# A change to a kernel

A Trainium2 kernel in Tile for eight cores. Each change is traced through the code before it is run; then its result is given, and at the end why.

## The inputs

From the reference program:

~~~python
kernel_name = 'mk_flamingo_gated_d1_seqx_r4_cf25af'
~~~

The reference program's inputs, by name, type and shape, before any split over the cores:

~~~text
x: bfloat16 [16, 512, 256]
ctx_512: bfloat16 [16, 1601, 128]
g_xattn: bfloat16 [1]
g_ffn: bfloat16 [1]
L0_xattn_Wk: bfloat16 [256, 256]
L0_xattn_bk: bfloat16 [256]
L0_xattn_Wq: bfloat16 [256, 256]
L0_xattn_bq: bfloat16 [256]
L0_xattn_Wv: bfloat16 [256, 256]
L0_xattn_bv: bfloat16 [256]
L0_xattn_Wck: bfloat16 [128, 256]
L0_xattn_bck: bfloat16 [256]
L0_xattn_Wcq: bfloat16 [256, 256]
L0_xattn_bcq: bfloat16 [256]
L0_xattn_Wcv: bfloat16 [128, 256]
L0_xattn_bcv: bfloat16 [256]
L0_xattn_Wp: bfloat16 [256, 256]
L0_xattn_bp: bfloat16 [256]
L0_ffn_Wg: bfloat16 [256, 32]
L0_ffn_W1: bfloat16 [32, 256, 128]
L0_ffn_W2: bfloat16 [32, 128, 256]
L0_ffn_W3: bfloat16 [32, 256, 128]
L0_ffn_Ws1: bfloat16 [256, 256]
L0_ffn_Ws2: bfloat16 [256, 256]
L0_ffn_Ws3: bfloat16 [256, 256]
~~~

## The kernel

This version passes the check below.

~~~python
import concourse.bass as bass
import concourse.tile as tile
from concourse import mybir
from concourse.masks import make_identity
from concourse.kernels.custom_comms.mesh import tile_mesh_alltoall_device
F32 = mybir.dt.float32
BF = mybir.dt.bfloat16
I32 = mybir.dt.int32
AF = mybir.ActivationFunctionType
OP = mybir.AluOpType
AX = mybir.AxisListType
PSUM = bass.MemoryType.PSUM
DRAM = bass.MemoryType.DRAM
ET = mybir.EngineType
T, D, NKC, CC, H, E, HID = 512, 256, 1601, 128, 16, 32, 128
NKT = 13
REM = NKC - 12 * 128
TINY = 2.0**-43
BLOCKS = [(0, 0, 256), (0, 256, 256), (1, 0, 256), (1, 256, 128), (1, 384, 128)]
GROUPS = [list(range(8))]
def input_shard_spec():
    return {}
class Unit:
    def __init__(self, gen, now):
        self.gen, self.done = gen, False
        self.now = now
        self.step(now)
    def step(self, now):
        try:
            self.cost, d = next(self.gen)
            self.ready = now + d
        except StopIteration:
            self.done = True
def kernel(tc, ins, outs):
    nc = tc.nc
    V, S, G, PE = nc.vector, nc.scalar, nc.gpsimd, nc.tensor
    out = outs[0]
    pid = nc.partition_id()
    with (
        tc.tile_pool(name="const", bufs=1) as cp,
        tc.tile_pool(name="work", bufs=2) as wk,
        tc.tile_pool(name="probs", bufs=6) as pp,
        tc.tile_pool(name="dram", bufs=5, space=DRAM) as dp,
        tc.tile_pool(name="psS", bufs=3, space=PSUM) as psS,
        tc.tile_pool(name="psA", bufs=1, space=PSUM) as psA,
        tc.tile_pool(name="psM", bufs=1, space=PSUM) as psM,
        tc.manual_schedule(engines={ET.PE, ET.Activation}),
    ):
        wide = [True, 0]
        def misc(dt=F32):
            if wide[0]:
                wide[1] += 1
                if wide[1] % 4:
                    t = psS.tile([128, 1024] if dt == F32 else [128, 2048], dt, name="S", tag="S")
                    return t[:, 0 : 512 if dt == F32 else 1024]
            return psM.tile([128, 512] if dt == F32 else [128, 1024], dt, name="m", tag="m")[:]
        xt, cx = [], []
        for b in range(2):
            t = cp.tile([128, 4, D], BF, name=f"x{b}")
            xt.append(t)
            c = cp.tile([128, NKT, CC], BF, name=f"ctx{b}")
            V.memset(c[:, 12, :], 0.0)
            cx.append(c)
        def load_batch(b):
            src = ins["x"][bass.ds(pid * 2 + b, 1)].rearrange("o (t p) d -> p (o t) d", p=128)
            nc.sync.dma_start(out=xt[b][:], in_=src)
            cs = ins["ctx_512"][bass.ds(pid * 2 + b, 1)]
            nc.sync.dma_start(out=cx[b][:, 0:12, :], in_=cs[:, 0:1536, :].rearrange("o (t p) d -> p (o t) d", p=128))
            nc.sync.dma_start(out=cx[b][0:REM, 12, :], in_=cs[:, 1536:NKC, :].rearrange("o p d -> p (o d)"))
        wraw = {}
        def load_w(nm, q):
            w = ins["L0_xattn_" + nm]
            t = cp.tile([128, w.shape[0] // 128, D], BF, name=nm + "r")
            q.dma_start(out=t[:], in_=w.rearrange("(p c) f -> p c f", p=128))
            wraw[nm] = t
        for nm in ("Wq", "Wk", "Wv"):
            load_w(nm, S)
        load_batch(0)
        for nm in ("Wcq", "Wck", "Wcv"):
            load_w(nm, S)
        brow = cp.tile([6, D], BF, name="brow")
        for i, nm in enumerate(("bq", "bk", "bcq", "bck", "bv", "bcv")):
            S.dma_start(out=brow[i : i + 1, :], in_=ins["L0_xattn_" + nm].rearrange("(o f) -> o f", o=1))
        wp = cp.tile([128, 2, D], BF, name="wp")
        nc.sync.dma_start(out=wp[:], in_=ins["L0_xattn_Wp"].rearrange("(c p) f -> p c f", p=128))
        V.tensor_scalar(wp[:], wp[:], TINY, None, op0=OP.mult)
        bpb = cp.tile([128, D], BF, name="bpb")
        nc.sync.dma_start(out=bpb[:], in_=ins["L0_xattn_bp"].rearrange("(o f) -> o f", o=1).broadcast_to([128, D]))
        gx = cp.tile([128, 2], BF, name="gx")
        nc.sync.dma_start(out=gx[:, 0:1], in_=ins["g_xattn"].rearrange("(o f) -> o f", o=1).broadcast_to([128, 1]))
        nc.sync.dma_start(out=gx[:, 1:2], in_=ins["g_ffn"].rearrange("(o f) -> o f", o=1).broadcast_to([128, 1]))
        wg = cp.tile([128, 2, E], BF, name="wg")
        nc.sync.dma_start(out=wg[:], in_=ins["L0_ffn_Wg"].rearrange("(p c) e -> p c e", p=128))
        load_batch(1)
        w1 = cp.tile([128, E + 2, 2, HID], BF, name="w1")
        w3 = cp.tile([128, E + 2, 2, HID], BF, name="w3")
        w2 = cp.tile([128, E + 2, D], BF, name="w2")
        for s in range(2):
            nc.sync.dma_start(out=w1[:, E + s], in_=ins["L0_ffn_Ws1"][:, s * 128 : s * 128 + 128].rearrange("(p c) h -> p c h", p=128))
            nc.sync.dma_start(out=w3[:, E + s], in_=ins["L0_ffn_Ws3"][:, s * 128 : s * 128 + 128].rearrange("(p c) h -> p c h", p=128))
            nc.sync.dma_start(out=w2[:, E + s], in_=ins["L0_ffn_Ws2"][s * 128 : s * 128 + 128, :])
        for e0 in range(0, E, 8):
            nc.sync.dma_start(out=w1[:, e0 : e0 + 8].rearrange("p e c h -> p e (c h)"), in_=ins["L0_ffn_W1"][e0 : e0 + 8].rearrange("e (p c) h -> p e (c h)", p=128))
            nc.sync.dma_start(out=w3[:, e0 : e0 + 8].rearrange("p e c h -> p e (c h)"), in_=ins["L0_ffn_W3"][e0 : e0 + 8].rearrange("e (p c) h -> p e (c h)", p=128))
            nc.sync.dma_start(out=w2[:, e0 : e0 + 8], in_=ins["L0_ffn_W2"][e0 : e0 + 8].rearrange("e h d -> h e d"))
        ident = cp.tile([128, 128], BF, name="ident")
        make_identity(nc, ident[:])
        tri = cp.tile([128, 2, 128], BF, name="tri")
        G.memset(tri[:], 1.0)
        G.affine_select(out=tri[:], in_=tri[:], pattern=[[0, 2], [1, 128]], compare_op=OP.is_ge, fill=0.0, base=0, channel_multiplier=-1)
        tg = cp.tile([128, 2], F32, name="tg")
        S.activation(tg[:], gx[:], AF.Tanh)
        bpg = cp.tile([128, D], F32, name="bpg")
        G.tensor_scalar(bpg[:], bpb[:], tg[:, 0:1], None, op0=OP.mult)
        bias = cp.tile([128, 2, 6], F32, name="bias")
        for g in range(2):
            mt = misc(BF)
            PE.transpose(mt[:, 0:6], brow[:, g * 128 : (g + 1) * 128], ident[0:6, 0:6])
            V.tensor_copy(bias[:, g, :], mt[:, 0:6])
        bvs = cp.tile([128, 2], F32, name="bvs")
        V.tensor_tensor(bvs[:], bias[:, :, 4], bias[:, :, 5], op=OP.add)
        V.tensor_scalar(bvs[:], bvs[:], 1.0 / TINY, None, op0=OP.mult)
        half = cp.tile([128, 2], F32, name="half")
        hr = cp.tile([128, 4, 2, 16], BF, name="hr")
        G.memset(hr[:], 0.0)
        G.memset(hr[:, :, 0, :], 1.0)
        mt = misc(BF)
        PE.transpose(mt[:, 0:128], hr[:].rearrange("p j s d -> p (j s d)"), ident[:])
        V.tensor_copy(half[:, 0:1], mt[:, 0:1])
        V.tensor_scalar(half[:, 1:2], half[:, 0:1], -1.0, 1.0, op0=OP.mult, op1=OP.add)
        def rsqrt(var, n, nm):
            v = wk.tile([128, n], F32, name="rsv" + nm)
            V.tensor_scalar(v[:], var, 1e-5, None, op0=OP.add)
            ti = wk.tile([128, n], I32, name="rsi" + nm)
            V.tensor_scalar(ti[:], v[:].bitcast(I32), 1, None, op0=OP.logical_shift_right)
            y = wk.tile([128, n], F32, name="rsy" + nm)
            V.tensor_scalar(y[:].bitcast(I32), ti[:], -1.0, float(0x5F3759DF), op0=OP.mult, op1=OP.add)
            a = wk.tile([128, n], F32, name="rsa" + nm)
            for _ in range(4):
                V.tensor_tensor(a[:], y[:], y[:], op=OP.mult)
                V.tensor_tensor(a[:], a[:], v[:], op=OP.mult)
                V.tensor_scalar(a[:], a[:], -0.5, 1.5, op0=OP.mult, op1=OP.add)
                V.tensor_tensor(y[:], y[:], a[:], op=OP.mult)
            return y
        def layernorm(src, n, nm):
            mv = wk.tile([128, n, 2], F32, name="mv" + nm)
            for t in range(n):
                st = wk.tile([128, 6], F32, name="st" + nm)
                V.bn_stats(st[:], src(t))
                V.bn_aggr(mv[:, t, :], st[:])
            r = rsqrt(mv[:, :, 1], n, nm)
            xn = wk.tile([128, n, D], BF, name="xn" + nm, bufs=1)
            for t in range(n):
                V.tensor_scalar(xn[:, t, :], src(t), mv[:, t, 0:1], r[:, t : t + 1], op0=OP.subtract, op1=OP.mult)
            return xn
        kT, kcT, vS, vC, qT, qcT = {}, {}, {}, {}, {}, {}
        done = set()
        def project(b):
            xn = layernorm(lambda t: xt[b][:, t, :], 4, "a")
            xT = wk.tile([128, 2, T], BF, name="xT", bufs=1)
            kT[b] = cp.tile([128, 2, T], BF, name=f"kT{b}")
            qT[b] = cp.tile([128, 4, T], BF, name=f"qT{b}")
            qcT[b] = cp.tile([128, 4, T], BF, name=f"qcT{b}")
            kcT[b] = cp.tile([128, 2, NKT * 128], BF, name=f"kcT{b}")
            vS[b] = cp.tile([128, 4, H, 17], BF, name=f"vS{b}")
            vC[b] = cp.tile([128, NKT, H, 17], BF, name=f"vC{b}")
            G.memset(vS[b][:, :, :, 16:17], TINY)
            G.memset(vC[b][:, 0:12, :, 16:17], TINY)
            G.memset(vC[b][:, 12, :, 16:17], 0.0)
            G.memset(vC[b][0:REM, 12, :, 16:17], TINY)
            yield 560, 6000
            mt = misc(BF)
            mv_ = mt.rearrange("p (c t) -> p c t", c=2)
            for t in range(4):
                for c in range(2):
                    PE.transpose(mv_[:, c, t * 128 : (t + 1) * 128], xn[:, t, :].rearrange("p (d c) -> p c d", c=2)[:, c, :], ident[:])
            V.tensor_copy(xT[:], mv_)
            yield 540, 1200
            def proj(nm, g):
                mt = misc()
                for c in range(2):
                    PE.matmul(mt, wraw[nm][:, c, g * 128 : (g + 1) * 128], xT[:, c, :], start=(c == 0), stop=(c == 1))
                return mt
            def qp(dst, nm, bi, g):
                mt = proj(nm, g)
                for s_ in range(2):
                    V.tensor_scalar(dst[:, 2 * g + s_, :], mt, bias[:, g, bi : bi + 1], half[:, s_ : s_ + 1], op0=OP.add, op1=OP.mult)
                done.add((nm, b, g))
            def kp(g):
                mt = proj("Wk", g)
                V.tensor_scalar(kT[b][:, g, :], mt, bias[:, g, 1:2], None, op0=OP.add)
                done.add(("Wk", b, g))
            ctxT = wk.tile([128, NKT * 128], BF, name="ctxT", bufs=1)
            def cT(k0):
                n = min(4, NKT - k0)
                mt = misc(BF)
                for k in range(n):
                    PE.transpose(mt[:, k * 128 : (k + 1) * 128], cx[b][:, k0 + k, :], ident[:])
                V.tensor_copy(ctxT[:, k0 * 128 : (k0 + n) * 128], mt[:, 0 : n * 128])
            def kc(g, k0):
                n = min(4, NKT - k0)
                mt = misc()
                PE.matmul(mt[:, 0 : n * 128], wraw["Wck"][:, 0, g * 128 : (g + 1) * 128], ctxT[:, k0 * 128 : (k0 + n) * 128], start=True, stop=True)
                V.tensor_scalar(kcT[b][:, g, k0 * 128 : (k0 + n) * 128], mt[:, 0 : n * 128], bias[:, g, 3:4], None, op0=OP.add)
                for k in range(k0, k0 + n):
                    done.add(("Wck", b, g, k))
            def vc(k0):
                n = min(2, NKT - k0)
                mt = misc()
                for k in range(n):
                    PE.matmul(mt[:, k * 256 : k * 256 + 256], ctxT[:, (k0 + k) * 128 : (k0 + k + 1) * 128], wraw["Wcv"][:, 0, :], start=True, stop=True)
                V.tensor_copy(vC[b][:, k0 : k0 + n, :, 0:16].rearrange("p t h d -> p (t h) d"), mt[:, 0 : n * 256].rearrange("p (th d) -> p th d", d=16))
                for k in range(k0, k0 + n):
                    done.add(("Wcv", b, k))
            qp(qT[b], "Wq", 0, 0)
            yield 540, 1500
            kp(0)
            yield 280, 1000
            cT(0)
            yield 540, 800
            qp(qcT[b], "Wcq", 2, 0)
            yield 280, 1500
            kc(0, 0)
            for t2 in range(2):
                yield 540, 1000
                mt = misc()
                for t in range(2):
                    for c in range(2):
                        PE.matmul(mt[:, t * 256 : t * 256 + 256], xT[:, c, (t2 * 2 + t) * 128 : (t2 * 2 + t + 1) * 128], wraw["Wv"][:, c, :], start=(c == 0), stop=(c == 1))
                V.tensor_copy(vS[b][:, t2 * 2 : t2 * 2 + 2, :, 0:16].rearrange("p t h d -> p (t h) d"), mt.rearrange("p (th d) -> p th d", d=16))
                done.add(("Wv", b, t2 * 2))
                done.add(("Wv", b, t2 * 2 + 1))
            for k0 in range(0, NKT, 4):
                if k0:
                    yield 280, 1000
                    cT(k0)
                    yield 280, 800
                    kc(0, k0)
                for k in range(k0, min(NKT, k0 + 4), 2):
                    yield 280, 1000
                    vc(k)
            yield 540, 1000
            qp(qT[b], "Wq", 0, 1)
            yield 540, 1500
            kp(1)
            yield 540, 1000
            qp(qcT[b], "Wcq", 2, 1)
            for k0 in range(0, NKT, 4):
                yield 280, 1000
                kc(1, k0)
        now = [0.0]
        units = []
        proj_units = {}
        def add_unit(gen):
            u = Unit(gen, now[0])
            units.append(u)
            return u
        def run_units(budget, span):
            end = now[0] + span
            while True:
                for u in units:
                    if not u.done and u.ready <= now[0] and u.cost <= budget:
                        budget -= u.cost
                        u.step(now[0] + 600)
                        break
                else:
                    break
            now[0] = end
            units[:] = [u for u in units if not u.done]
        def need(key):
            u = proj_units[key[1]]
            while key not in done:
                u.step(now[0])
                now[0] += 600
        steps, cur, w = [], [], 0
        for bi, (b, q0, Q) in enumerate(BLOCKS):
            for g in range(4):
                segs = [(0, kt, max(0, kt * 128 - q0)) for kt in range((q0 + Q) // 128)] + [(1, kt, 0) for kt in range(NKT)]
                for si, (sc, kt, lo) in enumerate(segs):
                    last = si == len(segs) - 1
                    while lo < Q:
                        n = min(Q - lo, 512 - w)
                        dg = sc == 0 and q0 + lo == kt * 128
                        cur.append((bi, g, sc, kt, lo, n, w, dg, last and lo + n == Q, si == 0 and lo == 0))
                        w += n
                        lo += n
                        if w == 512:
                            steps.append(cur)
                            cur, w = [], 0
        if cur:
            steps.append(cur)
        yqs = {}
        x2s = {}
        def normalise(bi, g, acc):
            b, q0, Q = BLOCKS[bi]
            n = Q // 128
            if g == 0:
                yqs[bi] = wk.tile([128, n, D], BF, name=f"yq{n}")
            rc = wk.tile([128, 2, 2, 4], F32, name="rc")
            V.reciprocal(rc[:, 0:n], acc[:, 0:n, :, :, 16])
            ty = wk.tile([128, 2, 2, 4, 16], F32, name="ty")
            V.tensor_tensor(ty[:, 0:n].rearrange("p a b c d -> p (a b c) d"), acc[:, 0:n, :, :, 0:16].rearrange("p a b c d -> p (a b c) d"), rc[:, 0:n].rearrange("p a b c -> p (a b c)").unsqueeze(2).broadcast_to([128, n * 8, 16]), op=OP.mult)
            for t in range(n):
                dst = yqs[bi][:, t, :].rearrange("p (g r s d) -> p g s r d", g=2, r=4, s=2)[:, g // 2, g % 2]
                V.tensor_tensor(dst, ty[:, t, 0], ty[:, t, 1], op=OP.add)
            if g == 3:
                add_unit(post(bi))
        def emit_S(st):
            sp = [psS.tile([128, 1024], F32, name="S", tag="S")[:].rearrange("p (h q) -> p h q", h=2) for _ in range(2)]
            for bi, g, sc, kt, lo, n, off, dg, last, first in st:
                b, q0, Q = BLOCKS[bi]
                need(("Wq" if sc == 0 else "Wcq", b, g // 2))
                need(("Wk", b, g // 2) if sc == 0 else ("Wck", b, g // 2, kt))
            for bi, g, sc, kt, lo, n, off, dg, last, first in st:
                b, q0, Q = BLOCKS[bi]
                kk, qq = (kT, qT) if sc == 0 else (kcT, qcT)
                for j in range(4):
                    r = 32 * j
                    PE.matmul(sp[j // 2][:, j % 2, off : off + n], kk[b][r : r + 32, g // 2, kt * 128 : (kt + 1) * 128], qq[b][r : r + 32, g, q0 + lo : q0 + lo + n], start=True, stop=True)
            return sp
        def emit_exp(st, sp):
            W = st[-1][6] + st[-1][5]
            Ps = []
            for hp in range(2):
                P = pp.tile([128, 2, 512], BF, name="P")
                Ps.append(P)
                S.activation(P[:, :, 0:W], sp[hp][:, :, 0:W], AF.Exp, scale=0.25)
            for s in st:
                if s[7]:
                    for P in Ps:
                        G.tensor_tensor(P[:, :, s[6] : s[6] + 128], P[:, :, s[6] : s[6] + 128], tri[:], op=OP.mult)
            return Ps
        avq = []
        accs = {}
        def emit_AV():
            while avq:
                (bi, g, sc, kt, lo, n, off, dg, last, first), Ps = avq.pop(0)
                b, q0, Q = BLOCKS[bi]
                need(("Wv" if sc == 0 else "Wcv", b, kt))
                if first:
                    accs[0] = psA.tile([128, 2, 2, 4, 17], F32, name="acc")
                vv = vS if sc == 0 else vC
                for i in range(n // 128):
                    for j in range(4):
                        PE.matmul(accs[0][:, lo // 128 + i, sc, j, :], Ps[j // 2][:, j % 2, off + i * 128 : off + (i + 1) * 128], vv[b][:, kt, 8 * (g // 2) + 2 * j + g % 2, :], start=(first and i == 0 and j == 0), stop=(last and i == n // 128 - 1), skip_group_check=True)
                if last:
                    normalise(bi, g, accs[0])
                    return
        macc = cp.tile([128, E], F32, name="macc")
        G.memset(macc[:], 0.0)
        def post(bi):
            b, q0, Q = BLOCKS[bi]
            n = Q // 128
            yq = yqs[bi]
            xb = wk.tile([128, n, D], F32, name=f"xb{n}")
            for t in range(n):
                G.tensor_tensor(xb[:, t, :], xt[b][:, q0 // 128 + t, :], bpg[:], op=OP.add)
            yield 80 * 2 * n, 1200
            yT = wk.tile([128, 2, Q], BF, name=f"yT{n}")
            mt = misc(BF)
            for t in range(n):
                for c in range(2):
                    PE.transpose(mt[:, c * Q + t * 128 : c * Q + (t + 1) * 128], yq[:, t, c * 128 : (c + 1) * 128], ident[:])
            for c in range(2):
                V.tensor_scalar(yT[:, c, :], mt[:, c * Q : (c + 1) * Q], bvs[:, c : c + 1], None, op0=OP.add)
            yield 280 * n, 1000
            x2 = cp.tile([128, n, D], F32, name=f"x2_{bi}")
            mt = misc()
            for t in range(n):
                for c in range(2):
                    PE.matmul(mt[:, t * D : (t + 1) * D], yT[:, c, t * 128 : (t + 1) * 128], wp[:, c, :], start=(c == 0), stop=(c == 1))
            V.scalar_tensor_tensor(x2[:], mt[:, 0 : n * D].rearrange("p (t d) -> p t d", d=D), tg[:, 0:1], xb[:], op0=OP.mult, op1=OP.add)
            xn = layernorm(lambda t: x2[:, t, :], n, f"f{n}")
            yield 80 * 2 * n, 5500
            xT2 = cp.tile([128, 2, Q], BF, name=f"xT2_{bi}")
            mt = misc(BF)
            for t in range(n):
                for c in range(2):
                    PE.transpose(mt[:, c * Q + t * 128 : c * Q + (t + 1) * 128], xn[:, t, :].rearrange("p (d c) -> p c d", c=2)[:, c, :], ident[:])
            V.tensor_copy(xT2[:], mt[:, 0 : 2 * Q].rearrange("p (c q) -> p c q", c=2))
            yield 60 * n, 900
            mt = misc()
            for t in range(n):
                for c in range(2):
                    PE.matmul(mt[:, t * E : (t + 1) * E], xT2[:, c, t * 128 : (t + 1) * 128], wg[:, c, :], start=(c == 0), stop=(c == 1))
            lg = wk.tile([128, n, E], F32, name=f"lg{n}")
            V.tensor_copy(lg[:], mt[:, 0 : n * E].rearrange("p (t e) -> p t e", e=E))
            mx = wk.tile([128, n, 8], F32, name=f"mx{n}")
            ng = wk.tile([128, n], F32, name=f"ng{n}")
            for t in range(n):
                V.max(mx[:, t, :], lg[:, t, :])
            V.tensor_scalar(ng[:], mx[:, :, 0], -1.0, None, op0=OP.mult)
            yield 0, 1500
            ex = wk.tile([128, n, E], F32, name=f"ex{n}")
            sm = wk.tile([128, n], F32, name=f"sm{n}")
            for t in range(n):
                S.activation(ex[:, t, :], lg[:, t, :], AF.Exp, bias=ng[:, t : t + 1], accum_out=sm[:, t : t + 1])
            wv = wk.tile([128, n, E], BF, name=f"wv{n}")
            rs = wk.tile([128, n], F32, name=f"rs{n}")
            V.reciprocal(rs[:], sm[:])
            for t in range(n):
                V.tensor_copy(mx[:, t, 4:8], mx[:, t, 0:1].broadcast_to([128, 4]))
                rp = wk.tile([128, E], F32, name="rp")
                V.match_replace(rp[:], mx[:, t, :], lg[:, t, :], 3.0e38)
                mk = wk.tile([128, E], F32, name="mk")
                V.tensor_tensor(mk[:], rp[:], lg[:, t, :], op=OP.not_equal)
                G.tensor_tensor(macc[:], macc[:], mk[:], op=OP.add)
                V.scalar_tensor_tensor(wv[:, t, :], ex[:, t, :], rs[:, t : t + 1], mk[:], op0=OP.mult, op1=OP.mult)
            yield 80 * n, 3000
            wT = wk.tile([E, Q], BF, name=f"wT{n}")
            mw = misc(BF)
            for t in range(n):
                PE.transpose(mw[0:E, t * 128 : (t + 1) * 128], wv[:, t, :], ident[:])
            V.tensor_copy(wT[:], mw[0:E, 0:Q])
            wd = dp.tile([E, Q], BF, name=f"wd{bi}", bufs=1)
            nc.sync.dma_start(out=wd[:], in_=wT[:])
            x2s[bi] = (x2, xT2, wd)
        def ffn(bi):
            b, q0, Q = BLOCKS[bi]
            x2, xT2, wd = x2s[bi]
            n = Q // 128
            wbt = wk.tile([128, E * 256], BF, name="wb", bufs=1)
            wb = wbt[:, 0 : E * Q].rearrange("p (e q) -> p e q", e=E)
            nc.sync.dma_start(out=wbt[:, 0 : E * Q], in_=wd[:].rearrange("(o e) q -> o (e q)", o=1).broadcast_to([128, E * Q]))
            y = psA.tile([128, 2, D], F32, name="y", tag="acc")
            order = [E, E + 1] + list(range(E))
            for i, e in enumerate(order):
                h = misc()
                for k, w in enumerate((w1, w3)):
                    for c in range(2):
                        PE.matmul(h[:, k * 256 : k * 256 + Q], w[:, e, c, :], xT2[:, c, :], start=(c == 0), stop=(c == 1))
                th = wk.tile([128, Q], BF, name=f"th{n}", bufs=3)
                S.activation(th[:], h[:, 0:Q], AF.Tanh, scale=0.5)
                u = wk.tile([128, Q], BF, name=f"u{n}", bufs=3)
                V.scalar_tensor_tensor(u[:], th[:], 1.0, h[:, 0:Q], op0=OP.add, op1=OP.mult)
                v = wk.tile([128, Q], BF, name=f"v{n}", bufs=3)
                V.scalar_tensor_tensor(v[:], u[:], 0.5, h[:, 256 : 256 + Q], op0=OP.mult, op1=OP.mult)
                if e < E:
                    gm = wk.tile([128, Q], BF, name=f"g{n}", bufs=3)
                    G.tensor_tensor(gm[:], v[:], wb[:, e, :], op=OP.mult)
                else:
                    gm = v
                for t in range(n):
                    PE.matmul(y[:, t, :], gm[:, t * 128 : (t + 1) * 128], w2[:, e, :], start=(i == 0 and t == 0), stop=(i == E + 1), skip_group_check=True)
            send(bi, y)
        sndt = cp.tile([128, 8 * 256], BF, name="snd")
        G.memset(sndt[:], 0.0)
        def send(bi, y):
            b, q0, Q = BLOCKS[bi]
            x2 = x2s[bi][0]
            n = Q // 128
            snd = sndt[:].rearrange("p (r f) -> p r f", r=8)
            for t in range(n):
                rcvt = wk.tile([128, 8 * 256], BF, name="rcv", bufs=1)
                rcv = rcvt[:].rearrange("p (r f) -> p r f", r=8)
                V.scalar_tensor_tensor(snd[:, 0, :], y[:, t, :], tg[:, 1:2], x2[:, t, :], op0=OP.mult, op1=OP.add)
                tile_mesh_alltoall_device(tc, rcv, snd, replica_groups=GROUPS)
                nc.sync.dma_start(out=out.rearrange("(r b) q d -> b q r d", b=2)[b, q0 + t * 128 : q0 + (t + 1) * 128], in_=rcv)
        proj_units[0] = Unit(project(0), 0.0)
        sp = emit_S(steps[0])
        Ps = emit_exp(steps[0], sp)
        add_unit(proj_units[0].gen and iter(()))
        units.append(proj_units[0])
        wide[0] = False
        for i in range(len(steps)):
            prev = (steps[i], Ps)
            if i + 1 < len(steps):
                if any(BLOCKS[s[0]][0] == 1 for s in steps[i + 1]) and 1 not in proj_units:
                    proj_units[1] = add_unit(project(1))
                sp = emit_S(steps[i + 1])
            emit_AV()
            avq += [(s, Ps) for s in steps[i]]
            if proj_units[0].done and 1 not in proj_units:
                proj_units[1] = add_unit(project(1))
            run_units(800, 1808)
            if i + 1 < len(steps):
                Ps = emit_exp(steps[i + 1], sp)
        while avq:
            emit_AV()
        wide[0] = True
        while units:
            u = units[0]
            if u.done:
                units.pop(0)
            else:
                u.step(now[0])
        for bi in range(len(BLOCKS)):
            ffn(bi)
~~~

## The check

Each version is built for the chip and then run in the instruction-level simulator with its race detector on. The run must end, and the outputs must be finite and agree with the reference within bounds. A version can fail by a data race, a semaphore race, a deadlock, NaN or inf, wrong values, a read of memory that it has not written, or a refusal by the build. The simulator fills memory that was never written with NaN and refuses most reads of bytes that still belong to an earlier tile. Tile gives a tile its slot at its first write; tiles of one tag take their slots in the order in which the code first writes them, while other ready work may be reordered; a deadlock over slots is found when the kernel is built.

## Change 1, to the kernel above

~~~diff
--- before.py
+++ after.py
@@ -44,7 +44,7 @@
         tc.tile_pool(name="psS", bufs=3, space=PSUM) as psS,
         tc.tile_pool(name="psA", bufs=1, space=PSUM) as psA,
         tc.tile_pool(name="psM", bufs=1, space=PSUM) as psM,
-        tc.manual_schedule(engines={ET.PE, ET.Activation}),
+        tc.manual_schedule(engines={ET.PE, ET.Activation, ET.DVE}),
     ):
         wide = [True, 0]
         def misc(dt=F32):
@@ -63,9 +63,11 @@
             cx.append(c)
         def load_batch(b):
             src = ins["x"][bass.ds(pid * 2 + b, 1)].rearrange("o (t p) d -> p (o t) d", p=128)
-            nc.sync.dma_start(out=xt[b][:], in_=src)
+            nc.sync.dma_start(out=xt[b][:, 0:2], in_=src[:, 0:2])
+            nc.sync.dma_start(out=xt[b][:, 2:4], in_=src[:, 2:4])
             cs = ins["ctx_512"][bass.ds(pid * 2 + b, 1)]
-            nc.sync.dma_start(out=cx[b][:, 0:12, :], in_=cs[:, 0:1536, :].rearrange("o (t p) d -> p (o t) d", p=128))
+            for k0, k1 in ((0, 4), (4, 12)):
+                nc.sync.dma_start(out=cx[b][:, k0:k1, :], in_=cs[:, k0 * 128 : k1 * 128, :].rearrange("o (t p) d -> p (o t) d", p=128))
             nc.sync.dma_start(out=cx[b][0:REM, 12, :], in_=cs[:, 1536:NKC, :].rearrange("o p d -> p (o d)"))
         wraw = {}
         def load_w(nm, q):
@@ -73,14 +75,15 @@
             t = cp.tile([128, w.shape[0] // 128, D], BF, name=nm + "r")
             q.dma_start(out=t[:], in_=w.rearrange("(p c) f -> p c f", p=128))
             wraw[nm] = t
-        for nm in ("Wq", "Wk", "Wv"):
+        warm = cp.tile([128, 1], F32, name="warm")
+        V.memset(warm[:], 0.0)
+        S.activation(warm[:], warm[:], AF.Exp)
+        for nm in ("Wq", "Wk", "Wcq", "Wck", "Wv", "Wcv"):
             load_w(nm, S)
         load_batch(0)
-        for nm in ("Wcq", "Wck", "Wcv"):
-            load_w(nm, S)
         brow = cp.tile([6, D], BF, name="brow")
         for i, nm in enumerate(("bq", "bk", "bcq", "bck", "bv", "bcv")):
-            S.dma_start(out=brow[i : i + 1, :], in_=ins["L0_xattn_" + nm].rearrange("(o f) -> o f", o=1))
+            nc.sync.dma_start(out=brow[i : i + 1, :], in_=ins["L0_xattn_" + nm].rearrange("(o f) -> o f", o=1))
         wp = cp.tile([128, 2, D], BF, name="wp")
         nc.sync.dma_start(out=wp[:], in_=ins["L0_xattn_Wp"].rearrange("(c p) f -> p c f", p=128))
         V.tensor_scalar(wp[:], wp[:], TINY, None, op0=OP.mult)
@@ -111,7 +114,6 @@
         tg = cp.tile([128, 2], F32, name="tg")
         S.activation(tg[:], gx[:], AF.Tanh)
         bpg = cp.tile([128, D], F32, name="bpg")
-        G.tensor_scalar(bpg[:], bpb[:], tg[:, 0:1], None, op0=OP.mult)
         bias = cp.tile([128, 2, 6], F32, name="bias")
         for g in range(2):
             mt = misc(BF)
@@ -128,35 +130,30 @@
         PE.transpose(mt[:, 0:128], hr[:].rearrange("p j s d -> p (j s d)"), ident[:])
         V.tensor_copy(half[:, 0:1], mt[:, 0:1])
         V.tensor_scalar(half[:, 1:2], half[:, 0:1], -1.0, 1.0, op0=OP.mult, op1=OP.add)
-        def rsqrt(var, n, nm):
-            v = wk.tile([128, n], F32, name="rsv" + nm)
-            V.tensor_scalar(v[:], var, 1e-5, None, op0=OP.add)
-            ti = wk.tile([128, n], I32, name="rsi" + nm)
-            V.tensor_scalar(ti[:], v[:].bitcast(I32), 1, None, op0=OP.logical_shift_right)
-            y = wk.tile([128, n], F32, name="rsy" + nm)
-            V.tensor_scalar(y[:].bitcast(I32), ti[:], -1.0, float(0x5F3759DF), op0=OP.mult, op1=OP.add)
-            a = wk.tile([128, n], F32, name="rsa" + nm)
-            for _ in range(4):
-                V.tensor_tensor(a[:], y[:], y[:], op=OP.mult)
-                V.tensor_tensor(a[:], a[:], v[:], op=OP.mult)
-                V.tensor_scalar(a[:], a[:], -0.5, 1.5, op0=OP.mult, op1=OP.add)
-                V.tensor_tensor(y[:], y[:], a[:], op=OP.mult)
-            return y
-        def layernorm(src, n, nm):
-            mv = wk.tile([128, n, 2], F32, name="mv" + nm)
-            for t in range(n):
-                st = wk.tile([128, 6], F32, name="st" + nm)
-                V.bn_stats(st[:], src(t))
-                V.bn_aggr(mv[:, t, :], st[:])
-            r = rsqrt(mv[:, :, 1], n, nm)
-            xn = wk.tile([128, n, D], BF, name="xn" + nm, bufs=1)
-            for t in range(n):
-                V.tensor_scalar(xn[:, t, :], src(t), mv[:, t, 0:1], r[:, t : t + 1], op0=OP.subtract, op1=OP.mult)
-            return xn
+        def ln_stats(src, mv, t):
+            st = wk.tile([128, 6], F32, name="st", bufs=4)
+            V.bn_stats(st[:], src)
+            V.bn_aggr(mv[:, t, :], st[:])
+        def rsqrt_start(mv, n):
+            v = wk.tile([128, 4], F32, name="rsv")
+            V.tensor_scalar(v[:, 0:n], mv[:, 0:n, 1], 1e-5, None, op0=OP.add)
+            y = wk.tile([128, 4], F32, name="rsy")
+            V.tensor_scalar(y[:, 0:n].bitcast(I32), v[:, 0:n].bitcast(I32), 1, None, op0=OP.logical_shift_right)
+            V.tensor_scalar(y[:, 0:n].bitcast(I32), y[:, 0:n].bitcast(I32), -1.0, float(0x5F3759DF), op0=OP.mult, op1=OP.add)
+            return v, y
+        def rsqrt_newton(v, y, n, times=1):
+            a = wk.tile([128, 4], F32, name="rsa")
+            for _ in range(times):
+                V.tensor_tensor(a[:, 0:n], y[:, 0:n], y[:, 0:n], op=OP.mult)
+                V.scalar_tensor_tensor(a[:, 0:n], a[:, 0:n], -0.5, v[:, 0:n], op0=OP.mult, op1=OP.mult)
+                V.scalar_tensor_tensor(y[:, 0:n], a[:, 0:n], 1.5, y[:, 0:n], op0=OP.add, op1=OP.mult)
+        def ln_apply(dst, src, mv, y, t):
+            V.tensor_scalar(dst, src, mv[:, t, 0:1], y[:, t : t + 1], op0=OP.subtract, op1=OP.mult)
         kT, kcT, vS, vC, qT, qcT = {}, {}, {}, {}, {}, {}
         done = set()
         def project(b):
-            xn = layernorm(lambda t: xt[b][:, t, :], 4, "a")
+            mv = cp.tile([128, 4, 2], F32, name=f"mv{b}")
+            xn = wk.tile([128, 4, D], BF, name="xna", bufs=1)
             xT = wk.tile([128, 2, T], BF, name="xT", bufs=1)
             kT[b] = cp.tile([128, 2, T], BF, name=f"kT{b}")
             qT[b] = cp.tile([128, 4, T], BF, name=f"qT{b}")
@@ -168,28 +165,35 @@
             G.memset(vC[b][:, 0:12, :, 16:17], TINY)
             G.memset(vC[b][:, 12, :, 16:17], 0.0)
             G.memset(vC[b][0:REM, 12, :, 16:17], TINY)
-            yield 560, 6000
-            mt = misc(BF)
-            mv_ = mt.rearrange("p (c t) -> p c t", c=2)
-            for t in range(4):
-                for c in range(2):
-                    PE.transpose(mv_[:, c, t * 128 : (t + 1) * 128], xn[:, t, :].rearrange("p (d c) -> p c d", c=2)[:, c, :], ident[:])
-            V.tensor_copy(xT[:], mv_)
-            yield 540, 1200
-            def proj(nm, g):
+            def evac(on_act, dst, src, bi):
+                if on_act:
+                    S.activation(dst, src, AF.Identity, bias=bi)
+                else:
+                    V.tensor_scalar(dst, src, bi, None, op0=OP.add)
+            def proj(nm, g, lo, hi):
                 mt = misc()
                 for c in range(2):
-                    PE.matmul(mt, wraw[nm][:, c, g * 128 : (g + 1) * 128], xT[:, c, :], start=(c == 0), stop=(c == 1))
-                return mt
-            def qp(dst, nm, bi, g):
-                mt = proj(nm, g)
+                    PE.matmul(mt[:, 0 : hi - lo], wraw[nm][:, c, g * 128 : (g + 1) * 128], xT[:, c, lo:hi], start=(c == 0), stop=(c == 1))
+                return mt[:, 0 : hi - lo]
+            def qp(dst, nm, bi, g, lo=0, hi=T):
+                mt = proj(nm, g, lo, hi)
                 for s_ in range(2):
-                    V.tensor_scalar(dst[:, 2 * g + s_, :], mt, bias[:, g, bi : bi + 1], half[:, s_ : s_ + 1], op0=OP.add, op1=OP.mult)
-                done.add((nm, b, g))
-            def kp(g):
-                mt = proj("Wk", g)
-                V.tensor_scalar(kT[b][:, g, :], mt, bias[:, g, 1:2], None, op0=OP.add)
-                done.add(("Wk", b, g))
+                    V.tensor_scalar(dst[:, 2 * g + s_, lo:hi], mt, bias[:, g, bi : bi + 1], half[:, s_ : s_ + 1], op0=OP.add, op1=OP.mult)
+                for t in range(lo, hi, 256):
+                    done.add((nm, b, g, t // 256))
+            def kp(g, lo=0, hi=T, on_act=False):
+                mt = proj("Wk", g, lo, hi)
+                evac(on_act, kT[b][:, g, lo:hi], mt, bias[:, g, 1:2])
+                for t in range(lo, hi, 256):
+                    done.add(("Wk", b, g, t // 256))
+            def vproj(t2):
+                mt = misc()
+                for t in range(2):
+                    for c in range(2):
+                        PE.matmul(mt[:, t * 256 : t * 256 + 256], xT[:, c, (t2 * 2 + t) * 128 : (t2 * 2 + t + 1) * 128], wraw["Wv"][:, c, :], start=(c == 0), stop=(c == 1))
+                V.tensor_copy(vS[b][:, t2 * 2 : t2 * 2 + 2, :, 0:16].rearrange("p t h d -> p (t h) d"), mt.rearrange("p (th d) -> p th d", d=16))
+                done.add(("Wv", b, t2 * 2))
+                done.add(("Wv", b, t2 * 2 + 1))
             ctxT = wk.tile([128, NKT * 128], BF, name="ctxT", bufs=1)
             def cT(k0):
                 n = min(4, NKT - k0)
@@ -212,41 +216,67 @@
                 V.tensor_copy(vC[b][:, k0 : k0 + n, :, 0:16].rearrange("p t h d -> p (t h) d"), mt[:, 0 : n * 256].rearrange("p (th d) -> p th d", d=16))
                 for k in range(k0, k0 + n):
                     done.add(("Wcv", b, k))
-            qp(qT[b], "Wq", 0, 0)
-            yield 540, 1500
-            kp(0)
-            yield 280, 1000
-            cT(0)
-            yield 540, 800
-            qp(qcT[b], "Wcq", 2, 0)
-            yield 280, 1500
-            kc(0, 0)
-            for t2 in range(2):
-                yield 540, 1000
-                mt = misc()
-                for t in range(2):
-                    for c in range(2):
-                        PE.matmul(mt[:, t * 256 : t * 256 + 256], xT[:, c, (t2 * 2 + t) * 128 : (t2 * 2 + t + 1) * 128], wraw["Wv"][:, c, :], start=(c == 0), stop=(c == 1))
-                V.tensor_copy(vS[b][:, t2 * 2 : t2 * 2 + 2, :, 0:16].rearrange("p t h d -> p (t h) d"), mt.rearrange("p (th d) -> p th d", d=16))
-                done.add(("Wv", b, t2 * 2))
-                done.add(("Wv", b, t2 * 2 + 1))
-            for k0 in range(0, NKT, 4):
-                if k0:
-                    yield 280, 1000
+            def ctxpart():
+                for k0 in range(0, NKT, 4):
                     cT(k0)
                     yield 280, 800
                     kc(0, k0)
-                for k in range(k0, min(NKT, k0 + 4), 2):
+                    for k in range(k0, min(NKT, k0 + 4), 2):
+                        yield 280, 1000
+                        vc(k)
                     yield 280, 1000
-                    vc(k)
-            yield 540, 1000
+            for h in range(2):
+                tt = (2 * h, 2 * h + 1)
+                for t in tt:
+                    ln_stats(xt[b][:, t, :], mv, t)
+                yield 0, 900
+                mvh = mv[:, 2 * h : 2 * h + 2]
+                v_, y_ = rsqrt_start(mvh, 2)
+                rsqrt_newton(v_, y_, 2, 3)
+                yield 0, 900
+                for t in tt:
+                    ln_apply(xn[:, t, :], xt[b][:, t, :], mvh, y_, t - 2 * h)
+                yield 280, 1200
+                mt = misc(BF)
+                mv_ = mt[:, 0:512].rearrange("p (c t) -> p c t", c=2)
+                for t in tt:
+                    for c in range(2):
+                        PE.transpose(mv_[:, c, (t - 2 * h) * 128 : (t - 2 * h + 1) * 128], xn[:, t, :].rearrange("p (d c) -> p c d", c=2)[:, c, :], ident[:])
+                V.tensor_copy(xT[:, :, 256 * h : 256 * h + 256], mv_)
+                yield 280, 1200
+                if b == 0:
+                    kp(0, 256 * h, 256 * h + 256, h == 0)
+                    yield 280, 1200
+                    qp(qT[b], "Wq", 0, 0, 256 * h, 256 * h + 256)
+                    yield 540, 1200
+                    vproj(h)
+                    yield 540, 1200
+                if b == 0 and h == 0:
+                    qp(qcT[b], "Wcq", 2, 0, 0, 256)
+                    yield 280, 1200
+                    yield from ctxpart()
+            if b == 1:
+                kp(0)
+                yield 540, 1200
+                qp(qT[b], "Wq", 0, 0)
+                yield 540, 1200
+                vproj(0)
+                yield 540, 1200
+                vproj(1)
+                yield 540, 1200
+                qp(qcT[b], "Wcq", 2, 0)
+                yield 280, 1200
+                yield from ctxpart()
+            else:
+                qp(qcT[b], "Wcq", 2, 0, 256, 512)
+                yield 540, 1200
+            kp(1)
+            yield 540, 1200
             qp(qT[b], "Wq", 0, 1)
-            yield 540, 1500
-            kp(1)
-            yield 540, 1000
+            yield 540, 1200
             qp(qcT[b], "Wcq", 2, 1)
             for k0 in range(0, NKT, 4):
-                yield 280, 1000
+                yield 280, 1200
                 kc(1, k0)
         now = [0.0]
         units = []
@@ -255,17 +285,18 @@
             u = Unit(gen, now[0])
             units.append(u)
             return u
-        def run_units(budget, span):
-            end = now[0] + span
+        budget = [0.0]
+        def run_units(span):
+            budget[0] = min(budget[0] + 400, 800)
             while True:
                 for u in units:
-                    if not u.done and u.ready <= now[0] and u.cost <= budget:
-                        budget -= u.cost
-                        u.step(now[0] + 600)
+                    if not u.done and u.ready <= now[0] and u.cost <= budget[0]:
+                        budget[0] -= u.cost
+                        u.step(now[0])
                         break
                 else:
                     break
-            now[0] = end
+            now[0] += span
             units[:] = [u for u in units if not u.done]
         def need(key):
             u = proj_units[key[1]]
@@ -309,8 +340,8 @@
             sp = [psS.tile([128, 1024], F32, name="S", tag="S")[:].rearrange("p (h q) -> p h q", h=2) for _ in range(2)]
             for bi, g, sc, kt, lo, n, off, dg, last, first in st:
                 b, q0, Q = BLOCKS[bi]
-                need(("Wq" if sc == 0 else "Wcq", b, g // 2))
-                need(("Wk", b, g // 2) if sc == 0 else ("Wck", b, g // 2, kt))
+                need(("Wq" if sc == 0 else "Wcq", b, g // 2, (q0 + lo) // 256))
+                need(("Wk", b, g // 2, kt // 2) if sc == 0 else ("Wck", b, g // 2, kt))
             for bi, g, sc, kt, lo, n, off, dg, last, first in st:
                 b, q0, Q = BLOCKS[bi]
                 kk, qq = (kT, qT) if sc == 0 else (kcT, qcT)
@@ -370,8 +401,19 @@
                 for c in range(2):
                     PE.matmul(mt[:, t * D : (t + 1) * D], yT[:, c, t * 128 : (t + 1) * 128], wp[:, c, :], start=(c == 0), stop=(c == 1))
             V.scalar_tensor_tensor(x2[:], mt[:, 0 : n * D].rearrange("p (t d) -> p t d", d=D), tg[:, 0:1], xb[:], op0=OP.mult, op1=OP.add)
-            xn = layernorm(lambda t: x2[:, t, :], n, f"f{n}")
-            yield 80 * 2 * n, 5500
+            yield 0, 1000
+            mv = wk.tile([128, 2, 2], F32, name="mvf")
+            xn = wk.tile([128, n, D], BF, name=f"xnf{n}", bufs=1)
+            for t in range(n):
+                ln_stats(x2[:, t, :], mv, t)
+            yield 0, 800
+            v_, y_ = rsqrt_start(mv, n)
+            rsqrt_newton(v_, y_, n, 1)
+            yield 0, 800
+            rsqrt_newton(v_, y_, n, 2)
+            for t in range(n):
+                ln_apply(xn[:, t, :], x2[:, t, :], mv, y_, t)
+            yield 80 * 2 * n, 900
             xT2 = cp.tile([128, 2, Q], BF, name=f"xT2_{bi}")
             mt = misc(BF)
             for t in range(n):
@@ -398,6 +440,7 @@
             wv = wk.tile([128, n, E], BF, name=f"wv{n}")
             rs = wk.tile([128, n], F32, name=f"rs{n}")
             V.reciprocal(rs[:], sm[:])
+            yield 0, 600
             for t in range(n):
                 V.tensor_copy(mx[:, t, 4:8], mx[:, t, 0:1].broadcast_to([128, 4]))
                 rp = wk.tile([128, E], F32, name="rp")
@@ -457,9 +500,11 @@
                 tile_mesh_alltoall_device(tc, rcv, snd, replica_groups=GROUPS)
                 nc.sync.dma_start(out=out.rearrange("(r b) q d -> b q r d", b=2)[b, q0 + t * 128 : q0 + (t + 1) * 128], in_=rcv)
         proj_units[0] = Unit(project(0), 0.0)
+        need(("Wq", 0, 0, 0))
         sp = emit_S(steps[0])
         Ps = emit_exp(steps[0], sp)
-        add_unit(proj_units[0].gen and iter(()))
+        S.activation(tg[:], gx[:], AF.Tanh)
+        G.tensor_scalar(bpg[:], bpb[:], tg[:, 0:1], None, op0=OP.mult)
         units.append(proj_units[0])
         wide[0] = False
         for i in range(len(steps)):
@@ -472,7 +517,8 @@
             avq += [(s, Ps) for s in steps[i]]
             if proj_units[0].done and 1 not in proj_units:
                 proj_units[1] = add_unit(project(1))
-            run_units(800, 1808)
+            run_units(904)
+            run_units(904)
             if i + 1 < len(steps):
                 Ps = emit_exp(steps[i + 1], sp)
         while avq:
~~~

### Trace

1. The diff, in order.
- `manual_schedule` gains `ET.DVE`, so VectorE is issued in program order.
- `load_batch`: x is loaded in two halves, ctx tiles 0:12 in two pieces.
- New `warm` [128,1]; the weight loads are reordered on the ACT queue; the `brow` loads move to the SP queue.
- The early `bpg` write is removed.
- `layernorm`/`rsqrt` are split into `ln_stats`, `rsqrt_start`, `rsqrt_newton`, `ln_apply`; tags `st` (4), `rsv`, `rsy`, `rsa` (2) are shared.
- `project` works by halves, with `evac`, `vproj`, `ctxpart`; `done` keys gain a half index.
- `run_units` carries a budget and is called twice a step.
- `emit_S` needs the new keys; `post` gains yields and tag `mvf`; the prologue gains a `need`, a second `tg` write and the `bpg` write.

2. DVE in program order. Can VectorE wait for something issued only later? PE, ACT and VectorE now all follow one program order, and each producer is emitted before its consumer. `V.tensor_scalar(wp...)` waits on an SP load emitted above it. `bias` copies wait on transposes of `brow`, whose SP loads are earlier. Data edges therefore point backward; only slot reuse could form a cycle (steps 6 and 7). Whether `tile_mesh_alltoall_device` places work on VectorE is not printed.

3. Loads. `src[:, 0:2]` and `[:, 2:4]` cover t = 0..3. Pieces (0,4) and (4,12) cover ctx rows 0:512 and 512:1536; the remainder writes rows 0:65 of tile 12 over the earlier memset. All of `xt` and `cx` is written. The six `wraw` keys still exist before `project`. `warm` is memset before the Exp reads it.

4. `tg` and `bpg`. The removed `G.tensor_scalar` might leave `bpg` unwritten. The early `S.activation(tg...)` stays as context, and the prologue writes `tg` again with equal values, then `bpg`. The first reader of `bpg` is `post`, reached only through `normalise` with g == 3 inside the later loop. Closed by `G.tensor_scalar(bpg[:], bpb[:], tg[:, 0:1], ...)` before that loop.

5. Arithmetic of the norm. `a = y*y`, then `(a*-0.5)*v`, then `(a+1.5)*y`: the usual Newton step. Three steps from about 3.4% error give roughly 1.7e-3, 5e-6, then fp32 level, so dropping the fourth is harmless. The in-place integer step has the same bits in and out as the former `ti` path; elementwise overlap is exact, not shifted. Indices: h = 1 has `mvh = mv[:, 2:4]`, t - 2 = 0,1, and `y_` columns 0,1. In `post` with n = 1 only column 0 is written and read.

6. Slots of `rsv`/`rsy`, two each, held across yields. Could three be live, so that the third first write waits on a read later in DVE order? Project(0) and project(1) do not overlap in their norms: project(1) starts when project(0) is done, or at a b = 1 step, after block 1 has already needed `("Wck",0,1,12)`, the last key. Project(1) holds a pair only in its first few yields of each half. Block 0 has 4*(256+128+13*256) = 14848 columns, 29 steps; block 1 has 4*(896+3328) = 16896, 33 steps. So `post(0)` enters near step 29 and `post(1)` near 62. Project(1) is begun by about step 22, because g = 2 of block 0 forces the second half of project(0); its norm is over long before step 62. The most live at once is two. `rsa` and `st` are not held over a yield.

7. Other slots. `xnf{n}` has one slot and is held over one yield, so `post(1)` must not reach its apply before `post(0)` transposes. Budget income is 400 per call, cap 800; the ctx part of project(1) spends about 1120 in seven calls against 2800 gained, so `post(0)`'s costs of 320 and 560 are met, and it has some 66 calls before `post(1)` exists. `yq2` has two slots; block 2 writes the third near step 70, well after `post(0)` read its tile. The final drain finishes `units[0]` first. `xna`, `xT`, `ctxT` (one slot) are last read in project(0) before project(1) writes them. The new yield after `V.reciprocal(rs...)` holds `ex`, `lg`, `mx`, `rs`, with two slots each. Closed.

8. Does every `need` key appear? A missing key loops without end. steps[0] is (sc0, kt0, n256), (sc0, kt1, lo128, n128), (sc1, kt0, n128). It needs Wq half 0, Wk half 0, Wcq half 0, Wck tile 0. In h = 0: `kp(0,0,256)`, `qp Wq`, `vproj(0)`, `qp Wcq`, then `ctxpart` gives `kc(0,0)`. Middle: block 1, q0 = 256, asks half 1; kt 2,3 ask Wk half 1; both come from h = 1 and `qp(..., 256, 512)`. Last: block 4, q0 = 384, gives half 1, and for b = 1 `range(0, 512, 256)` adds 0 and 1. For g//2 = 1 the full-width `kp(1)`, `qp` add both halves. A block never spans a 256 boundary, so one key covers its queries. `Wv` tiles 0..3 come from `vproj(0)` and `vproj(1)`.

9. Half shapes. `mt[:, 0:512]` splits to [128,2,256]; transposes use (t-2h)*128 = 0,128; the copy fills `xT` columns 256h..256h+256. `kp(0,0,256)` reads only those. `kp(1)` runs after both halves. The matmul outputs of `proj` are 256 or 512 fp32, within one bank.

10. `evac` on ACT. Identity with a [128,1] fp32 bias reading PSUM and writing bf16 in SBUF: the Trainium skill's ScalarE page gives `func(scale*in+bias)`, with PSUM or SBUF operands and per-partition bias. Legal. It precedes the Exp of step 0 in program order, and that Exp depends on it through PE only.

11. PSUM. `emit_S` calls `tile()` for two S tiles and then `need` may write misc S tiles in wide mode; the slot comes at first write, so the misc tiles go first, and each is evacuated by an earlier-emitted instruction. No misc tile crosses a yield. After `wide[0] = False` only `psM` is used, so three S slots serve two at a time. Open AV sums live in `psA`, a different bank from the misc matmuls, so their start flags do not clear its written bits.

12. `run_units` cannot spin: every yielded delay is positive, so a stepped unit is not ready again at the same `now`. Space: the shared small tags replace more per-name tags, and the additions are a few bytes.

13. No fault was found. The riskiest new access is the `y_` pair kept across yields in two slots under fixed DVE order; it closes by the 29- and 33-step spacing of posts and project(1)'s early norm. The unseen part is the all-to-all helper under the manual DVE order. The forecast is a pass.

Verdict before the run: it passes the check (chance of passing: 82 in 100).

### Result

The version passed the check.

## Why change 1 passed

A near version deadlocked:

~~~text
concourse.bass_interp.DeadlockException: Deadlock detected!
Tile xb2_3738 (needed by I-3739, InstTensorTensor from kernel.py::387) is waiting for a slot of tag 'xb2' (without tag= or offset=, a tile's tag is its name) of pool 'work' (bufs=2); all of that tag's slots are held by xb2_1508, xb2_2669.
Tile yT2_3780 (needed by I-3786, InstTensorScalarPtr from kernel.py::395) is waiting for a slot of tag 'yT2' (without tag= or offset=, a tile's tag is its name) of pool 'work' (bufs=2); all of that tag's slots are held by yT2_1550, yT2_2720.
[cut]
~~~

From that version to this one:

~~~diff
--- before.py
+++ after.py
@@ -286,15 +286,16 @@
             units.append(u)
             return u
-        def run_units(budget, span):
-            end = now[0] + span
+        budget = [0.0]
+        def run_units(span):
+            budget[0] = min(budget[0] + 400, 800)
             while True:
                 for u in units:
-                    if not u.done and u.ready <= now[0] and u.cost <= budget:
-                        budget -= u.cost
-                        u.step(now[0] + 600)
+                    if not u.done and u.ready <= now[0] and u.cost <= budget[0]:
+                        budget[0] -= u.cost
+                        u.step(now[0])
                         break
                 else:
                     break
-            now[0] = end
+            now[0] += span
             units[:] = [u for u in units if not u.done]
         def need(key):
@@ -517,6 +518,6 @@
             if proj_units[0].done and 1 not in proj_units:
                 proj_units[1] = add_unit(project(1))
-            run_units(400, 904)
-            run_units(400, 904)
+            run_units(904)
+            run_units(904)
             if i + 1 < len(steps):
                 Ps = emit_exp(steps[i + 1], sp)
~~~

The place that could break most easily is `post`. For n = 2 its second yield, `yield 280 * n, 1000`, costs 560. The near version calls `run_units(400, 904)` with no carry, and the code runs a unit only if `u.cost <= budget`, so 560 never fits. The 320 of the first yield does fit.

Each two-tile `post` therefore emits its `xb` and `yT` work and then halts until the final drain. Blocks 0, 1 and 2 all have Q = 256, and `wk` gives `xb2` and `yT2` two slots each. The message shows exactly this: `xb2_3738` and `yT2_3780` wait while two earlier tiles hold each tag. Only those three blocks make tiles of these tags, one each, so the waiting tiles are those of `post(2)`, behind those of `post(0)` and `post(1)`.

The reads that would free them, the `wp` matmuls and the `scalar_tensor_tensor` into `x2`, come only in the drain. PE and VectorE are in manual order. The `scalar_tensor_tensor` sits on VectorE behind `post(2)`'s own write of `yT2`. The matmuls sit on PE behind the AV matmuls of blocks 3 and 4, whose one `acc` slot VectorE frees only after that write. That is a cycle.

In the passing version `budget[0] = min(budget[0] + 400, 800)` carries unspent budget, so 560 is reachable and `post(0)` moves on before `post(2)` writes. The rule comes from the code and the message. Tile finds this deadlock while building, so nothing reaches a chip.

The trace in hindsight. The forecast was right. Step 7 decided it: budget capped at 800 meets the costs 320 and 560. It applied this to `xnf{n}` and `yq2`; it did not trace `xb2` or `yT2`, the tags that the near version's message names. Step 13 then ranked the `y_` pair as riskiest.

Step 11 is false in "After `wide[0] = False` only `psM` is used": `wide[0] = True` returns before the drain, and `misc` then takes `psS` slots again, though no `emit_S` follows.

Recounted and sound: 14848 columns make 29 steps, 16896 make 33, and the ctx group costs 1120 over seven calls. The pass settles the doubt about the all-to-all helper under manual VectorE order, in the simulator only.

To carry over. When a change splits a scheduler's per-step budget, compare every unit's yield cost with the largest budget that can build up. A unit that cannot fit stalls while holding slots, and under manual engine order a later tile of the same tag can then close a cycle.
